# A change to a kernel

A Trainium2 kernel in Tile for eight cores. Each change is traced through the code before it is run; then its result is given, and at the end why.

## The inputs

From the reference program:

~~~python
kernel_name = 'mk_flamingo_gated_d1_seqx_r4_60c537'
~~~

The reference program's inputs, by name, type and shape, before any split over the cores:

~~~text
x: bfloat16 [4, 512, 256]
ctx_512: bfloat16 [4, 512, 128]
g_xattn: bfloat16 [1]
g_ffn: bfloat16 [1]
L0_xattn_Wk: bfloat16 [256, 256]
L0_xattn_bk: bfloat16 [256]
L0_xattn_Wq: bfloat16 [256, 256]
L0_xattn_bq: bfloat16 [256]
L0_xattn_Wv: bfloat16 [256, 256]
L0_xattn_bv: bfloat16 [256]
L0_xattn_Wck: bfloat16 [128, 256]
L0_xattn_bck: bfloat16 [256]
L0_xattn_Wcq: bfloat16 [256, 256]
L0_xattn_bcq: bfloat16 [256]
L0_xattn_Wcv: bfloat16 [128, 256]
L0_xattn_bcv: bfloat16 [256]
L0_xattn_Wp: bfloat16 [256, 256]
L0_xattn_bp: bfloat16 [256]
L0_ffn_Wg: bfloat16 [256, 8]
L0_ffn_Ws1: bfloat16 [256, 512]
L0_ffn_Ws3: bfloat16 [256, 512]
L0_ffn_Ws2: bfloat16 [512, 256]
L0_ffn_We1: bfloat16 [8, 256, 512]
L0_ffn_We3: bfloat16 [8, 256, 512]
L0_ffn_We2: bfloat16 [8, 512, 256]
~~~

## The kernel

This version passes the check below.

~~~python
from contextlib import ExitStack
import concourse.bass as bass
import concourse.tile as tile
from concourse import mybir
from concourse.masks import make_identity
BF = mybir.dt.bfloat16
HF = mybir.dt.float16
F32 = mybir.dt.float32
I32 = mybir.dt.int32
AF = mybir.ActivationFunctionType
OP = mybir.AluOpType
AX = mybir.AxisListType
ds = bass.ds
EPS = 1e-5
def input_shard_spec():
    return {
        "x": (("core_a", "core_b"), None, None),
        "ctx_512": (("core_a", "core_b"), None, None),
    }
def kernel(tc, ins, outs):
    nc = tc.nc
    x, ctx = ins["x"][:], ins["ctx_512"][:]
    out = outs[0][:]
    pid = nc.partition_id()
    par = pid % 2
    W = {k.replace("L0_xattn_", "").replace("L0_ffn_", ""): v[:] for k, v in ins.items()}
    with (
        tc.sbuf_pool(name="const", bufs=1) as cp,
        tc.sbuf_pool(name="work", bufs=1) as wp,
        tc.sbuf_pool(name="rot", bufs=3) as rp,
    ):
        def ctile(shape, dt, name):
            return cp.tile(shape, dt, name=name)
        stack = ExitStack()
        stack.enter_context(tc.manual_schedule())
        pp = stack.enter_context(tc.psum_pool(name="ps", bufs=1))
        def big(shape, dt, name):
            return pp.tile(shape, dt, name=name, tag="big", bufs=3)
        xs = ctile([128, 4, 256], BF, "xs")
        xv = x[0].rearrange("(j p) d -> p j d", p=128)
        cs = ctile([128, 4, 128], BF, "cs")
        nc.sync.dma_start(out=xs[:, 0:2], in_=xv[:, 0:2])
        nc.scalar.dma_start(out=xs[:, 2:4], in_=xv[:, 2:4])
        nc.sync.dma_start(out=cs[:], in_=ctx[0].rearrange("(j p) d -> p j d", p=128))
        def loadw(name, kt, n, eng):
            t = ctile([128, kt, n], BF, "w" + name)
            eng.dma_start(out=t[:], in_=W[name].rearrange("(k p) n -> p k n", p=128))
            return t
        wck = loadw("Wck", 1, 256, nc.scalar)
        wcv = loadw("Wcv", 1, 256, nc.scalar)
        wcq = loadw("Wcq", 2, 256, nc.sync)
        wq = loadw("Wq", 2, 256, nc.sync)
        wk = loadw("Wk", 2, 256, nc.sync)
        wv = loadw("Wv", 2, 256, nc.sync)
        xo = ctile([128, 2, 256], BF, "xo")
        xov = x[0].rearrange("(q s t p) d -> t s p q d", q=2, s=2, t=2, p=64)
        for s in range(2):
            nc.sync.dma_start(out=xo[64 * s:64 * s + 64], in_=xov[ds(par, 1), s].rearrange("t p q d -> (t p) q d"))
        wpj = loadw("Wp", 2, 256, nc.sync)
        wg = loadw("Wg", 2, 8, nc.sync)
        w1, w3, w2 = [None] * 9, [None] * 9, [None] * 9
        for e in range(9):
            if e == 0:
                s1, s3, s2 = W["Ws1"], W["Ws3"], W["Ws2"]
            else:
                s1, s3, s2 = W["We1"][e - 1], W["We3"][e - 1], W["We2"][e - 1]
            w1[e] = ctile([128, 2, 512], BF, f"w1_{e}")
            w3[e] = ctile([128, 2, 512], BF, f"w3_{e}")
            w2[e] = ctile([128, 4, 256], BF, f"w2_{e}")
            nc.sync.dma_start(out=w1[e][:], in_=s1.rearrange("(k p) n -> p k n", p=128))
            nc.sync.dma_start(out=w3[e][:], in_=s3.rearrange("(k p) n -> p k n", p=128))
            nc.sync.dma_start(out=w2[e][:], in_=s2.rearrange("(k p) n -> p k n", p=128))
        wz = ctile([128, 512], HF, "wz")
        nc.vector.memset(wz[:], 0.0)
        epst = ctile([128, 1], F32, "epst")
        nc.vector.memset(epst[:], EPS)
        dume = ctile([128, 1], F32, "dume")
        nc.scalar.activation(dume[:], epst[:], AF.Exp)
        mhalf = ctile([128, 4], F32, "mhalf")
        nc.vector.memset(mhalf[:], -0.5)
        ones_row = ctile([1, 256], HF, "ones_row")
        nc.vector.memset(ones_row[:], 1.0)
        identb = ctile([128, 128], BF, "identb")
        ident = ctile([128, 128], HF, "ident")
        for t in (identb, ident):
            nc.gpsimd.memset(t[:], 0.0)
            nc.gpsimd.affine_select(out=t[:], in_=t[:], compare_op=OP.not_equal, fill=1.0, base=0, pattern=[[-1, 128]], channel_multiplier=1)
        pm_i = ctile([128, 2], I32, "pm_i")
        nc.gpsimd.iota(pm_i[:], pattern=[[0, 2]], base=0, channel_multiplier=1)
        qcol = ctile([128, 2, 2], BF, "qcol")
        for i, n in enumerate(["bcq", "bq"]):
            nc.gpsimd.dma_start(out=qcol[:, i], in_=W[n].rearrange("(m p) -> p m", p=128), allow_slow_non_contiguous=True)
        va = wp.tile([128, 4, 16, 17], HF, name="va")
        vca = wp.tile([128, 4, 16, 17], HF, name="vca")
        nc.gpsimd.memset(vca[:, :, :, 16:17], 1.0)
        nc.gpsimd.memset(va[:, :, :, 16:17], 1.0)
        warm = pp.tile([128, 512], F32, name="warm", tag="acc1")
        def keep_warm(n):
            for _ in range(n):
                nc.tensor.matmul(warm[:], wz[:, 0:128], wz[:], start=True, stop=True)
        keep_warm(8)
        def ln_stats(src, n, tagp, tiles=False):
            st = wp.tile([128, n, 6], F32, name=tagp + "st")
            mv = wp.tile([128, n, 2], F32, name=tagp + "mv")
            ve = wp.tile([128, n], F32, name=tagp + "ve")
            rs = wp.tile([128, n], F32, name=tagp + "rs")
            for j in range(n):
                nc.vector.bn_stats(st[:, j], src[j] if tiles else src[:, j])
            for j in range(n):
                nc.vector.bn_aggr(mv[:, j], st[:, j])
            nc.vector.tensor_scalar(ve[:], mv[:, :, 1], EPS, None, op0=OP.add)
            nc.gpsimd.tensor_tensor(rs[:], ve[:], mhalf[:, 0:n], op=OP.pow)
            return mv, rs
        def ln_apply(dst, src, j, mv, rs, eng):
            eng.tensor_scalar(dst[:, j], src[:, j], mv[:, j, 0:1], rs[:, j:j + 1], op0=OP.subtract, op1=OP.mult)
        xn = wp.tile([128, 4, 256], HF, name="xn")
        xnT = wp.tile([128, 2, 4, 128], HF, name="xnT")
        cT = wp.tile([128, 4, 128], BF, name="cT")
        kT = wp.tile([128, 2, 512], HF, name="kT")
        kcT = wp.tile([128, 2, 512], HF, name="kcT")
        qm = wp.tile([128, 2, 2, 256], HF, name="qm")
        qcm = wp.tile([128, 2, 2, 256], HF, name="qcm")
        tpc = big([128, 4, 128], BF, "tpc")
        for j in range(4):
            nc.tensor.transpose(tpc[:, j], cs[:, j], identb[:])
        keep_warm(2)
        nc.scalar.copy(cT[:], tpc[:])
        pkc = big([128, 2, 512], F32, "pkc")
        for m in range(2):
            nc.tensor.matmul(pkc[:, m], wck[:, 0, 128 * m:128 * m + 128], cT[:].rearrange("p j t -> p (j t)"), start=True, stop=True)
        pmb = ctile([128, 2], I32, "pmb")
        nc.vector.tensor_scalar(pmb[:], pm_i[:], 4, 1, op0=OP.logical_shift_right, op1=OP.bitwise_and)
        pm = ctile([128, 2], F32, "pm")
        nc.vector.tensor_scalar(pm[:, 0:1], pmb[:, 0:1], 0.0, None, op0=OP.is_equal)
        nc.vector.tensor_scalar(pm[:, 1:2], pmb[:, 1:2], 1.0, None, op0=OP.is_equal)
        mv1, rs1 = ln_stats(xs, 4, "a")
        tri = ctile([128, 128], BF, "tri")
        nc.gpsimd.memset(tri[:], 1.0)
        nc.gpsimd.affine_select(out=tri[:], in_=tri[:], compare_op=OP.is_ge, fill=0.0, base=0, pattern=[[1, 128]], channel_multiplier=-1)
        mask = tri[:, ds(par * 64, 64)]
        podd = {kb: [wp.tile([128, 2, 2, 256], BF, name=f"pod{kb}{i}") for i in range(2)] for kb in (1, 3)}
        for kb in (1, 3):
            for i in range(2):
                nc.gpsimd.memset(podd[kb][i][:, :, :, 64 * kb - 64:64 * kb], 0.0)
        gcol = ctile([128, 2], BF, "gcol")
        nc.gpsimd.dma_start(out=gcol[:, 0:1], in_=W["g_xattn"].unsqueeze(0).to_broadcast([128, 1]), allow_slow_non_contiguous=True)
        nc.gpsimd.dma_start(out=gcol[:, 1:2], in_=W["g_ffn"].unsqueeze(0).to_broadcast([128, 1]), allow_slow_non_contiguous=True)
        bcol = ctile([128, 2, 2], BF, "bcol")
        for i, n in enumerate(["bv", "bcv"]):
            nc.gpsimd.dma_start(out=bcol[:, i, :], in_=W[n].rearrange("(m p) -> p m", p=128), allow_slow_non_contiguous=True)
        bprow = ctile([1, 256], BF, "bprow")
        nc.gpsimd.dma_start(out=bprow[:], in_=W["bp"].unsqueeze(0))
        nc.scalar.copy(kcT[:], pkc[:])
        pvc = big([128, 4, 256], F32, "pvc")
        for j in range(4):
            nc.tensor.matmul(pvc[:, j], cT[:, j], wcv[:, 0], start=True, stop=True)
        keep_warm(2)
        for j in range(4):
            ln_apply(xn, xs, j, mv1, rs1, nc.vector)
        for jj in range(2):
            tpx = pp.tile([128, 2, 2, 128], HF, name="tpx0", tag="acc0") if jj == 0 else big([128, 2, 2, 128], HF, "tpx1")
            for j in range(2):
                for k in range(2):
                    nc.tensor.transpose(tpx[:, k, j], xn[:, 2 * jj + j, 128 * k:128 * k + 128], ident[:])
            (nc.vector.tensor_copy if jj == 1 else nc.scalar.copy)(xnT[:, :, 2 * jj:2 * jj + 2], tpx[:])
        nc.scalar.copy(vca[:, 0:2, :, 0:16], pvc[:, 0:2].rearrange("p j (h d) -> p j h d", h=16))
        nc.scalar.copy(vca[:, 2:4, :, 0:16], pvc[:, 2:4].rearrange("p j (h d) -> p j h d", h=16))
        def qmm(w, bi, m, p):
            for k in range(2):
                nc.tensor.matmul(p, w[:, k, 128 * m:128 * m + 128], xnT[:, k, :, ds(par * 64, 64)], start=(k == 0), stop=(k == 1))
        def qevac(dst, bi, m, p):
            nc.vector.scalar_tensor_tensor(dst[:, :, m], p.unsqueeze(1).to_broadcast([128, 2, 256]), qcolf[:, bi, m:m + 1], pm[:].unsqueeze(2).to_broadcast([128, 2, 256]), op0=OP.add, op1=OP.mult)
        qcolf = ctile([128, 2, 2], F32, "qcolf")
        nc.vector.tensor_copy(qcolf[:], qcol[:])
        pqc = big([128, 2, 512], F32, "pqc")
        for m in range(2):
            qmm(wcq, 0, m, pqc[:, m, 0:256])
        pqs = pp.tile([128, 2, 256], F32, name="pqs", tag="acc1")
        for m in range(2):
            qmm(wq, 1, m, pqs[:, m])
        for m in range(2):
            qevac(qcm, 0, m, pqc[:, m, 0:256])
        tg = ctile([128, 2], F32, "tg")
        def kmm(m, k, p):
            nc.tensor.matmul(p, wk[:, k, 128 * m:128 * m + 128], xnT[:, k].rearrange("p j t -> p (j t)"), start=(k == 0), stop=(k == 1))
        pk0 = big([128, 512], F32, "pk0")
        for k in range(2):
            kmm(0, k, pk0[:])
        nc.scalar.copy(kT[:, 0], pk0[:])
        late = {}
        def kproj1(k):
            if k == 0:
                late["k"] = pp.tile([128, 512], F32, name="pk1", tag="acc1")
            kmm(1, k, late["k"][:])
            if k == 1:
                nc.vector.tensor_copy(kT[:, 1], late["k"][:])
        def vproj(j):
            if j % 2 == 0:
                late["v"] = pp.tile([128, 2, 256], F32, name="pv", tag="acc1")
            p = late["v"]
            for k in range(2):
                nc.tensor.matmul(p[:, j % 2], xnT[:, k, j], wv[:, k], start=(k == 0), stop=(k == 1))
            if j % 2:
                nc.vector.tensor_copy(va[:, j - 1:j + 1, :, 0:16], p[:].rearrange("p j (h d) -> p j h d", h=16))
        for m in range(2):
            qevac(qm, 1, m, pqs[:, m])
        hooks = {i: [] for i in range(33)}
        for j in range(4):
            hooks[j].append(lambda j=j: vproj(j))
        for k in range(2):
            hooks[17 + k].append(lambda k=k: kproj1(k))
        yc = wp.tile([128, 2, 2, 2, 128], HF, name="yc")
        rall = wp.tile([128, 4, 2, 8], F32, name="rall")
        steps = [(m, ty, kb, gp) for m in range(2) for ty in range(2) for kb in range(4) for gp in range(2)]
        scs, accs = {}, {}
        def scores(i):
            m, ty, kb, gp = steps[i]
            lo = 64 * kb if ty == 1 else 0
            n = 256 - lo
            sc = scs[i] = big([128, 2, 512], F32, "sc")
            kk, qq = (kcT, qcm) if ty == 0 else (kT, qm)
            for pr in range(2):
                for g in range(2):
                    r0 = 32 * (2 * gp + g)
                    nc.tensor.matmul(sc[:, g, pr * n:pr * n + n], kk[r0:r0 + 32, m, 128 * kb:128 * kb + 128], qq[r0:r0 + 32, pr, m, lo:256], start=(pr == 0), stop=(pr == 1), skip_group_check=True)
        def softmax_pv(i):
            m, ty, kb, gp = steps[i]
            lo = 64 * kb if ty == 1 else 0
            n = 256 - lo
            sc = scs.pop(i)
            if kb == 0 and gp == 0:
                acc = accs[ty] = pp.tile([128, 2, 8, 17], F32, name=f"acc{ty}", tag=f"acc{ty}")
                nc.tensor.matmul(acc[:].rearrange("p a b c -> p (a b c)"), ident[:], wz[:, 0:272], start=True, stop=False, skip_group_check=True)
            acc = accs[ty]
            if ty == 1 and kb % 2:
                P = podd[kb][gp]
            else:
                P = rp.tile([128, 2, 2, 256], BF, name="P", bufs=4)
            nc.scalar.activation(P[:, :, :, lo:256], sc[:, :, 0:2 * n].rearrange("p g (r q) -> p g r q", r=2), AF.Exp, scale=0.25)
            if ty == 1:
                pd = P[:, :, :, lo:lo + 64].rearrange("p g r q -> p (g r) q")
                nc.vector.tensor_tensor(pd, pd, mask.unsqueeze(1).to_broadcast([128, 4, 64]), op=OP.mult)
            for g in range(2):
                for pr in range(2):
                    hh = (2 * gp + g) * 2 + pr
                    vv = (vca if ty == 0 else va)[:, kb, 8 * m + hh, :]
                    for qt in range(lo // 128, 2):
                        nc.tensor.matmul(acc[:, qt, hh, :], P[:, g, pr, 128 * qt:128 * qt + 128], vv, start=False, stop=(kb == 3), skip_group_check=True)
        def normalise(m, ty):
            acc = accs[ty]
            r = rall[:, 2 * m + ty]
            nc.vector.reciprocal(r, acc[:, :, :, 16])
            yv = yc[:, m, ty].rearrange("p q (a b) -> p q a b", a=8)
            nc.vector.tensor_tensor(yv, acc[:, :, :, 0:16], r.unsqueeze(3).to_broadcast([128, 2, 8, 16]), op=OP.mult)
        yT = wp.tile([128, 2, 256], HF, name="yT")
        def ytmm(p, m, ty, qt, first, last):
            nc.tensor.matmul(p, yc[:, m, ty, qt], ident[:], start=first, stop=last, skip_group_check=True)
        def ytrans0():
            t = pp.tile([128, 2, 128], F32, name="ty", tag="acc1")
            for qt in range(2):
                for ty in range(2):
                    ytmm(t[:, qt], 0, ty, qt, ty == 0, ty == 1)
            nc.vector.tensor_copy(yT[:, 0].rearrange("p (a b) -> p a b", a=2), t[:])
        def proj_start(qt):
            po[qt] = pp.tile([128, 256], F32, name="po0", tag="acc0") if qt == 0 else big([128, 256], F32, "po1")
            nc.tensor.matmul(po[qt][:], identb[:], xo[:, qt], start=True, stop=False)
        def proj(qt, m):
            nc.tensor.matmul(po[qt][:], yT[:, m, 128 * qt:128 * qt + 128], wps[:, m], start=False, stop=(m == 1))
        def ytrans1(qt):
            t1[qt] = big([128, 128], F32, f"ty{qt}")
            ytmm(t1[qt][:], 1, 0, qt, True, False)
        po, t1 = {}, {}
        brow = wp.tile([1, 256], HF, name="brow")
        bvs = ctile([128, 2], HF, "bvs")
        wps = ctile([128, 2, 256], HF, "wps")
        tf3 = ctile([128, 1], F32, "tf3")
        def hook_g():
            nc.scalar.activation(tg[:], gcol[:], AF.Exp, scale=2.0)
            nc.vector.tensor_scalar(tg[:], tg[:], 1.0, None, op0=OP.add)
            nc.vector.reciprocal(tg[:], tg[:])
            nc.vector.tensor_scalar(tg[:], tg[:], -2.0, 1.0, op0=OP.mult, op1=OP.add)
            nc.vector.tensor_scalar(tf3[:], tg[:, 1:2], 1.0 / 3.0, None, op0=OP.mult)
            nc.gpsimd.tensor_scalar(wps[:], wpj[:], tg[:, 0:1], None, op0=OP.mult)
            nc.vector.tensor_tensor(bvs[:], bcol[:, 0], bcol[:, 1], op=OP.add)
        def hook_b():
            pb = pp.tile([1, 256], F32, name="pb", tag="acc1")
            for k in range(2):
                nc.tensor.matmul(pb[:], bvs[:, k:k + 1], wps[:, k], start=(k == 0), stop=(k == 1))
            nc.vector.scalar_tensor_tensor(brow[:], bprow[:], tg[0:1, 0:1], pb[:], op0=OP.mult, op1=OP.add)
        hooks[10].append(lambda: normalise(0, 0))
        hooks[12].append(hook_g)
        hooks[16].append(lambda: normalise(0, 1))
        hooks[20].append(ytrans0)
        hooks[22].append(hook_b)
        hooks[26].append(lambda: normalise(1, 0))
        hooks[27].append(lambda: proj_start(0))
        hooks[28].append(lambda: proj(0, 0))
        hooks[30].append(lambda: proj_start(1))
        hooks[30].append(lambda: proj(1, 0))
        hooks[31].append(lambda: ytrans1(0))
        scores(0)
        scores(1)
        for i in range(32):
            if i + 2 < 32:
                scores(i + 2)
            for hk in hooks[i]:
                hk()
            softmax_pv(i)
        x1 = wp.tile([128, 2, 256], F32, name="x1")
        xn2 = wp.tile([128, 2, 256], HF, name="xn2")
        xT2 = wp.tile([128, 2, 256], HF, name="xT2")
        gw = wp.tile([128, 2, 8], F32, name="gw")
        nc.scalar.activation(dume[:], epst[:], AF.Silu)
        ytrans1(1)
        for qt in range(2):
            nc.tensor.matmul(po[qt][:], ones_row[:, 0:128], brow[:], start=False, stop=False)
        r = rall[:, 3]
        nc.vector.reciprocal(r, accs[1][:, :, :, 16])
        for qt in range(2):
            yv = yc[:, 1, 1, qt].rearrange("p (a b) -> p a b", a=8)
            nc.vector.tensor_tensor(yv, accs[1][:, qt, :, 0:16], r[:, qt].unsqueeze(2).to_broadcast([128, 8, 16]), op=OP.mult)
        for qt in range(2):
            ytmm(t1[qt][:], 1, 1, qt, False, True)
            (nc.scalar.copy if qt else nc.vector.tensor_copy)(yT[:, 1, 128 * qt:128 * qt + 128], t1[qt][:])
        for qt in range(2):
            proj(qt, 1)
        warm2 = pp.tile([128, 512], F32, name="warm2", tag="acc1")
        for _ in range(4):
            nc.tensor.matmul(warm2[:], wz[:, 0:128], wz[:], start=True, stop=True)
        mv2, rs2 = ln_stats([po[0][:], po[1][:]], 2, "b", True)
        tx = [big([128, 2, 128], HF, f"tx{i}") for i in range(2)]
        nb2 = wp.tile([128, 1], F32, name="nb2")
        nc.vector.scalar_tensor_tensor(nb2[:], mv2[:, 1, 0:1], -1.0, rs2[:, 1:2], op0=OP.mult, op1=OP.mult)
        nc.vector.tensor_scalar(xn2[:, 0], po[0][:], mv2[:, 0, 0:1], rs2[:, 0:1], op0=OP.subtract, op1=OP.mult)
        nc.scalar.activation(xn2[:, 1], po[1][:], AF.Identity, scale=rs2[:, 1:2], bias=nb2[:])
        for qt in range(2):
            for k in range(2):
                nc.tensor.transpose(tx[qt][:, k], xn2[:, qt, 128 * k:128 * k + 128], ident[:])
        nc.vector.tensor_copy(xT2[:, :, 0:128], tx[0][:])
        nc.scalar.copy(xT2[:, :, 128:256], tx[1][:])
        pg = big([128, 2, 8], F32, "pg")
        for qt in range(2):
            for k in range(2):
                nc.tensor.matmul(pg[:, qt], xT2[:, k, 128 * qt:128 * qt + 128], wg[:, k], start=(k == 0), stop=(k == 1))
        sg = wp.tile([128, 2, 8], F32, name="sg")
        nc.scalar.activation(sg[:], pg[:], AF.Tanh, scale=0.5)
        for qt in range(2):
            nc.scalar.copy(x1[:, qt], po[qt][:])
        nc.vector.tensor_scalar(sg[:], sg[:], 0.5, 0.5, op0=OP.mult, op1=OP.add)
        for qt in range(2):
            t8 = wp.tile([128, 8], F32, name=f"t8{qt}")
            nc.vector.max(t8[:], sg[:, qt])
            msk = wp.tile([128, 8], F32, name=f"msk{qt}")
            nc.vector.tensor_scalar(msk[:], sg[:, qt], t8[:, 1:2], None, op0=OP.is_ge)
            nc.vector.tensor_tensor(msk[:], msk[:], sg[:, qt], op=OP.mult)
            sm = wp.tile([128, 1], F32, name=f"sm{qt}")
            nc.vector.tensor_tensor(sm[:], t8[:, 0:1], t8[:, 1:2], op=OP.add)
            nc.vector.reciprocal(sm[:], sm[:])
            nc.vector.tensor_scalar(gw[:, qt], msk[:], sm[:], None, op0=OP.mult)
        stack.close()
        accm = wp.tile([128, 2, 256], F32, name="accm")
        with tc.psum_pool(name="ps4", bufs=2) as pp:
            for e in range(9):
                h = rp.tile([128, 4, 256], HF, name="h")
                for c2 in range(2):
                    p1 = pp.tile([128, 2, 256], F32, name="p1")
                    p3 = pp.tile([128, 2, 256], F32, name="p3")
                    for ci in range(2):
                        c = 2 * c2 + ci
                        for k in range(2):
                            nc.tensor.matmul(p1[:, ci], w1[e][:, k, 128 * c:128 * c + 128], xT2[:, k], start=(k == 0), stop=(k == 1))
                    for ci in range(2):
                        c = 2 * c2 + ci
                        for k in range(2):
                            nc.tensor.matmul(p3[:, ci], w3[e][:, k, 128 * c:128 * c + 128], xT2[:, k], start=(k == 0), stop=(k == 1))
                    s = rp.tile([128, 2, 256], F32, name="s")
                    nc.scalar.activation(s[:], p1[:], AF.Silu)
                    nc.vector.tensor_tensor(h[:, 2 * c2:2 * c2 + 2], s[:], p3[:], op=OP.mult)
                p2 = pp.tile([128, 2, 256], F32, name="p2")
                for qt in range(2):
                    for c in range(4):
                        nc.tensor.matmul(p2[:, qt], h[:, c, 128 * qt:128 * qt + 128], w2[e][:, c], start=(c == 0), stop=(c == 3))
                if e == 0:
                    nc.vector.tensor_copy(accm[:], p2[:])
                else:
                    for qt in range(2):
                        nc.vector.scalar_tensor_tensor(accm[:, qt], p2[:, qt], gw[:, qt, e - 1:e], accm[:, qt], op0=OP.mult, op1=OP.add)
        mine = wp.tile([128, 512], BF, name="mine")
        nc.vector.scalar_tensor_tensor(mine[:], accm[:].rearrange("p a b -> p (a b)"), tf3[:], x1[:].rearrange("p a b -> p (a b)"), op0=OP.mult, op1=OP.add)
        every = wp.tile([128, 8, 512], BF, name="every")
        with tc.collective(replica_groups=[list(range(8))], shared_outs=[every[:]], sems=1) as cc:
            (recv,) = cc.sems
            cc.remote_dma_broadcast_einops(every[:], mine[:], remote_sem=recv, repeat="R p f -> S p R f")
            cc.wait_inc(recv, 16, acquire=[every[:]])
        ov = out.rearrange("b (q s t p) d -> s t p b q d", q=2, s=2, t=2, p=64)
        ev = every[:].rearrange("p (b t) (q d) -> p t b q d", t=2, q=2)
        engs = [nc.sync, nc.scalar]
        for s in range(2):
            for t in range(2):
                for q in range(2):
                    engs[t].dma_start(out=ov[s, t, :, :, q], in_=ev[64 * s:64 * s + 64, t, :, q])
~~~

## The check

Each version is built for the chip and then run in the instruction-level simulator with its race detector on. The run must end, and the outputs must be finite and agree with the reference within bounds. A version can fail by a data race, a semaphore race, a deadlock, NaN or inf, wrong values, a read of memory that it has not written, or a refusal by the build. The simulator fills memory that was never written with NaN and refuses most reads of bytes that still belong to an earlier tile. Tile gives a tile its slot at its first write; tiles of one tag take their slots in the order in which the code first writes them, while other ready work may be reordered; a deadlock over slots is found when the kernel is built.

## Change 1, to the kernel above

~~~diff
--- before.py
+++ after.py
@@ -1,7 +1,8 @@
 from contextlib import ExitStack
 import concourse.bass as bass
 import concourse.tile as tile
-from concourse import mybir
+from concourse import dve_ops, mybir
+from concourse.expressions import RuntimeValue
 from concourse.masks import make_identity
 BF = mybir.dt.bfloat16
 HF = mybir.dt.float16
@@ -33,7 +34,8 @@
             return cp.tile(shape, dt, name=name)
         stack = ExitStack()
         stack.enter_context(tc.manual_schedule())
-        pp = stack.enter_context(tc.psum_pool(name="ps", bufs=1))
+        ppool = ExitStack()
+        pp = ppool.enter_context(tc.psum_pool(name="ps", bufs=1))
         def big(shape, dt, name):
             return pp.tile(shape, dt, name=name, tag="big", bufs=3)
         xs = ctile([128, 4, 256], BF, "xs")
@@ -53,9 +55,7 @@
         wk = loadw("Wk", 2, 256, nc.sync)
         wv = loadw("Wv", 2, 256, nc.sync)
         xo = ctile([128, 2, 256], BF, "xo")
-        xov = x[0].rearrange("(q s t p) d -> t s p q d", q=2, s=2, t=2, p=64)
-        for s in range(2):
-            nc.sync.dma_start(out=xo[64 * s:64 * s + 64], in_=xov[ds(par, 1), s].rearrange("t p q d -> (t p) q d"))
+        nc.sync.dma_start(out=xo[:], in_=x[0].rearrange("(q p t) d -> t p q d", q=2, t=2)[ds(par, 1)].rearrange("t p q d -> (t p) q d"))
         wpj = loadw("Wp", 2, 256, nc.sync)
         wg = loadw("Wg", 2, 8, nc.sync)
         w1, w3, w2 = [None] * 9, [None] * 9, [None] * 9
@@ -99,7 +99,7 @@
             for _ in range(n):
                 nc.tensor.matmul(warm[:], wz[:, 0:128], wz[:], start=True, stop=True)
         keep_warm(8)
-        def ln_stats(src, n, tagp, tiles=False):
+        def ln_stats(src, n, tagp, tiles=False, wp=wp):
             st = wp.tile([128, n, 6], F32, name=tagp + "st")
             mv = wp.tile([128, n, 2], F32, name=tagp + "mv")
             ve = wp.tile([128, n], F32, name=tagp + "ve")
@@ -137,11 +137,22 @@
         tri = ctile([128, 128], BF, "tri")
         nc.gpsimd.memset(tri[:], 1.0)
         nc.gpsimd.affine_select(out=tri[:], in_=tri[:], compare_op=OP.is_ge, fill=0.0, base=0, pattern=[[1, 128]], channel_multiplier=-1)
-        mask = tri[:, ds(par * 64, 64)]
+        mask = tri[:].rearrange("k (q t) -> k t q", t=2)[:, ds(par, 1), :]
         podd = {kb: [wp.tile([128, 2, 2, 256], BF, name=f"pod{kb}{i}") for i in range(2)] for kb in (1, 3)}
         for kb in (1, 3):
             for i in range(2):
                 nc.gpsimd.memset(podd[kb][i][:, :, :, 64 * kb - 64:64 * kb], 0.0)
+        ustr = ctile([128, 128], HF, "ustr")
+        nc.gpsimd.memset(ustr[:], 1.0)
+        nc.gpsimd.affine_select(out=ustr[:], in_=ustr[:], compare_op=OP.is_gt, fill=0.0, base=0, pattern=[[1, 128]], channel_multiplier=-1)
+        ones_sq = ctile([128, 128], HF, "ones_sq")
+        nc.gpsimd.memset(ones_sq[:], 1.0)
+        iotaf = ctile([128, 513], HF, "iotaf")
+        nc.gpsimd.iota(iotaf[:], pattern=[[1, 513]], base=0, channel_multiplier=0, allow_small_or_imprecise_dtypes=True)
+        iota8 = ctile([128, 8], F32, "iota8")
+        nc.gpsimd.iota(iota8[:], pattern=[[1, 8]], base=0, channel_multiplier=0, allow_small_or_imprecise_dtypes=True)
+        ones8 = ctile([128, 8], F32, "ones8")
+        nc.gpsimd.memset(ones8[:], 1.0)
         gcol = ctile([128, 2], BF, "gcol")
         nc.gpsimd.dma_start(out=gcol[:, 0:1], in_=W["g_xattn"].unsqueeze(0).to_broadcast([128, 1]), allow_slow_non_contiguous=True)
         nc.gpsimd.dma_start(out=gcol[:, 1:2], in_=W["g_ffn"].unsqueeze(0).to_broadcast([128, 1]), allow_slow_non_contiguous=True)
@@ -167,7 +178,7 @@
         nc.scalar.copy(vca[:, 2:4, :, 0:16], pvc[:, 2:4].rearrange("p j (h d) -> p j h d", h=16))
         def qmm(w, bi, m, p):
             for k in range(2):
-                nc.tensor.matmul(p, w[:, k, 128 * m:128 * m + 128], xnT[:, k, :, ds(par * 64, 64)], start=(k == 0), stop=(k == 1))
+                nc.tensor.matmul(p, w[:, k, 128 * m:128 * m + 128], xnT[:, k].rearrange("p j (i t) -> p t (j i)", t=2)[:, ds(par, 1), :], start=(k == 0), stop=(k == 1))
         def qevac(dst, bi, m, p):
             nc.vector.scalar_tensor_tensor(dst[:, :, m], p.unsqueeze(1).to_broadcast([128, 2, 256]), qcolf[:, bi, m:m + 1], pm[:].unsqueeze(2).to_broadcast([128, 2, 256]), op0=OP.add, op1=OP.mult)
         qcolf = ctile([128, 2, 2], F32, "qcolf")
@@ -209,6 +220,237 @@
             hooks[j].append(lambda j=j: vproj(j))
         for k in range(2):
             hooks[17 + k].append(lambda k=k: kproj1(k))
+        cni = wp.tile([1, 8], I32, name="cni")
+        ofi = wp.tile([1, 8], I32, name="ofi")
+        def shape_loader(eng):
+            nm = eng.engine.name
+            regs = [eng.alloc_register(f"cnt{nm}{i}") for i in range(8)]
+            one = eng.alloc_register(f"one{nm}")
+            eng.reg_mov(one, 1)
+            sh = [eng.shape_register(i) for i in range(8)]
+            two = []
+            if eng is nc.scalar:
+                st, nn = eng.alloc_register("st256"), eng.alloc_register("n2")
+                eng.reg_mov(st, 256)
+                eng.reg_mov(nn, 2)
+                two = [(st, nn)]
+            def load(i):
+                eng.load(regs[i:i + 4], cni[0:1, i:i + 4])
+                for r in range(i, i + 4):
+                    eng.move_shape([sh[r]], [[(one, regs[r])] + two])
+            return sh, load
+        psh, pload = shape_loader(nc.tensor)
+        vsh, vload = shape_loader(nc.vector)
+        ash, aload = shape_loader(nc.scalar)
+        aofr = [nc.scalar.alloc_register(f"yoff{i}") for i in range(8)]
+        aof = [RuntimeValue.of_register_unchecked(r, min_val=0, max_val=512) for r in aofr]
+        lmin = wp.tile([1, 1], F32, name="lmin")
+        flag = wp.tile([1, 1], I32, name="flag")
+        okg = wp.tile([128, 64], F32, name="okg")
+        okl = wp.tile([128, 64], F32, name="okl")
+        okh = wp.tile([128, 64], HF, name="okh")
+        state = {}
+        def ffn(po, big, close_psum, scope, sp, mine, fast):
+            x1 = sp.tile([128, 2, 256], F32, name="x1")
+            xn2 = sp.tile([128, 2, 256], HF, name="xn2")
+            xT2 = sp.tile([128, 2, 256], HF, name="xT2")
+            mv2, rs2 = ln_stats([po[0][:], po[1][:]], 2, "b", True, sp)
+            tx = [big([128, 2, 128], HF, f"tx{i}") for i in range(2)]
+            nb2 = sp.tile([128, 1], F32, name="nb2")
+            nc.vector.scalar_tensor_tensor(nb2[:], mv2[:, 1, 0:1], -1.0, rs2[:, 1:2], op0=OP.mult, op1=OP.mult)
+            nc.vector.tensor_scalar(xn2[:, 0], po[0][:], mv2[:, 0, 0:1], rs2[:, 0:1], op0=OP.subtract, op1=OP.mult)
+            nc.scalar.activation(xn2[:, 1], po[1][:], AF.Identity, scale=rs2[:, 1:2], bias=nb2[:])
+            for qt in range(2):
+                for k in range(2):
+                    nc.tensor.transpose(tx[qt][:, k], xn2[:, qt, 128 * k:128 * k + 128], ident[:])
+            nc.vector.tensor_copy(xT2[:, :, 0:128], tx[0][:])
+            nc.scalar.copy(xT2[:, :, 128:256], tx[1][:])
+            pg = big([128, 2, 8], F32, "pg")
+            for qt in range(2):
+                for k in range(2):
+                    nc.tensor.matmul(pg[:, qt], xT2[:, k, 128 * qt:128 * qt + 128], wg[:, k], start=(k == 0), stop=(k == 1))
+            for qt in range(2):
+                nc.scalar.copy(x1[:, qt], po[qt][:])
+            lg = sp.tile([128, 2, 8], F32, name="lg")
+            t8 = sp.tile([128, 2, 8], F32, name="t8")
+            ix = sp.tile([128, 2, 8], mybir.dt.uint32, name="ix")
+            oh = sp.tile([128, 2, 2, 8], HF, name="oh")
+            mk = sp.tile([128, 2, 8], HF, name="mk")
+            rm = sp.tile([128, 2, 8], F32, name="rm")
+            nc.vector.tensor_copy(lg[:], pg[:])
+            for qt in range(2):
+                nc.vector.max(t8[:, qt], lg[:, qt])
+            for qt in range(2):
+                nc.vector.max_index(ix[:, qt], t8[:, qt], lg[:, qt])
+            nc.vector.tensor_tensor(oh[:], ix[:, :, 0:2].unsqueeze(3).to_broadcast([128, 2, 2, 8]), iota8[:].unsqueeze(1).unsqueeze(1).to_broadcast([128, 2, 2, 8]), op=OP.is_equal)
+            nc.vector.tensor_tensor(mk[:], oh[:, :, 0], oh[:, :, 1], op=OP.add)
+            close_psum()
+            pm_ = scope.enter_context(tc.psum_pool(name="psm", bufs=1, reuse_waits="tile"))
+            def bank(shape, dt, name, tag, bufs=1):
+                return pm_.tile(shape, dt, name=name, tag=tag, bufs=bufs)
+            def gate_up(e, xg, c2, sr):
+                p1 = bank([128, 2, 256], F32, "p1", "p1", 2)
+                p3 = bank([128, 2, 256], F32, "p3", "p3", 2)
+                dyn = (lambda ap: ap) if sr is None else (lambda ap: ap.shape_from_register(sr))
+                for p, w in ((p1, w1[e]), (p3, w3[e])):
+                    for ci in range(2):
+                        c = 2 * c2 + ci
+                        for k in range(2):
+                            nc.tensor.matmul(dyn(p[:, ci]), w[:, k, 128 * c:128 * c + 128], dyn(xg[:, k]), start=(k == 0), stop=(k == 1), skip_group_check=True)
+                return p1, p3
+            def act_mul(e, c2, p1, p3, h):
+                s = rp.tile([128, 2, 256], F32, name="s", bufs=3)
+                ho = h[:, 2 * c2:2 * c2 + 2]
+                if e == 0:
+                    nc.scalar.activation(s[:], p1[:], AF.Silu)
+                    nc.vector.tensor_tensor(ho, s[:], p3[:], op=OP.mult)
+                else:
+                    a, v = ash[e - 1], vsh[e - 1]
+                    nc.scalar.activation(s[:].shape_from_register(a), p1[:].shape_from_register(a), AF.Silu)
+                    for ci in range(2):
+                        nc.vector.custom_op(dve_ops.TENSOR_MUL_SAT, out=ho[:, ci].shape_from_register(v), in0=s[:, ci].shape_from_register(v), in1=p3[:, ci].shape_from_register(v), s0=3.0e38, s1=-3.0e38)
+            oneh, xgs, hs = {}, {}, {}
+            def onehot(e):
+                if e >= 8:
+                    return
+                P = oneh[e] = rp.tile([128, 2, 256], BF, name="ohe", bufs=4)
+                for qt in range(2):
+                    nc.vector.tensor_scalar(P[:, qt], iotaf[:, 1:257], rm[:, qt, e:e + 1], None, op0=OP.is_equal)
+            def gather(e):
+                if e >= 8:
+                    return
+                p = bank([128, 2, 256], F32, "pxg", "xg", 2)
+                P = oneh.pop(e)
+                for k in range(2):
+                    for qt in range(2):
+                        nc.tensor.matmul(p[:, k].shape_from_register(psh[e]), xn2[:, qt, 128 * k:128 * k + 128], P[:, qt].shape_from_register(psh[e]), start=(qt == 0), stop=(qt == 1), skip_group_check=True)
+                xgs[e] = p
+            def xg_evac(e):
+                if e >= 8:
+                    return
+                p = xgs[e]
+                xg = xgs[e] = rp.tile([128, 2, 256], BF, name="xg", bufs=4)
+                for k in range(2):
+                    nc.vector.tensor_copy(xg[:, k].shape_from_register(vsh[e]), p[:, k].shape_from_register(vsh[e]))
+            h0 = sp.tile([128, 4, 256], HF, name="h0")
+            g0 = gate_up(0, xT2, 0, None)
+            rk = bank([128, 88], F32, "rk", "xg", 2)
+            nc.tensor.matmul(rk[:, 0:8], ustr[:], mk[:, 0], start=True, stop=True)
+            nc.tensor.matmul(rk[:, 8:16], ustr[:], mk[:, 1], start=True, stop=False)
+            nc.tensor.matmul(rk[:, 8:16], ones_sq[:], mk[:, 0], start=False, stop=True)
+            nc.tensor.matmul(rk[:, 16:24], ones_sq[:], mk[:, 0], start=True, stop=False)
+            nc.tensor.matmul(rk[:, 16:24], ones_sq[:], mk[:, 1], start=False, stop=True)
+            nc.tensor.matmul(rk[0:1, 24:88], ones_sq[:, 0:1], okh[:], start=True, stop=True)
+            g1 = gate_up(0, xT2, 1, None)
+            act_mul(0, 0, *g0, h0)
+            nc.vector.scalar_tensor_tensor(rm[:], rk[:, 0:16].rearrange("p (q e) -> p q e", q=2), 1.0, mk[:], op0=OP.add, op1=OP.mult)
+            nc.vector.tensor_scalar(cni[:], rk[0:1, 16:24], 1.0, None, op0=OP.max)
+            onehot(0)
+            rks = sp.tile([128, 88], F32, name="rks")
+            nc.vector.tensor_copy(rks[:], rk[:])
+            vload(0)
+            pload(0)
+            p2s = [bank([128, 2, 256], F32, f"p2{i}", f"p2{i}") for i in range(2)]
+            for i in range(2):
+                nc.tensor.matmul(p2s[i][:], wz[:, 0:128], wz[:], start=True, stop=True, skip_group_check=True)
+            act_mul(0, 1, *g1, h0)
+            aload(0)
+            onehot(1)
+            gather(0)
+            xg_evac(0)
+            onehot(2)
+            gather(1)
+            xg_evac(1)
+            vload(4)
+            pload(4)
+            onehot(3)
+            inc = sp.tile([128, 8], F32, name="inc")
+            go = sp.tile([128, 2, 8], F32, name="go")
+            pr = sp.tile([128, 2, 2, 8], F32, name="pr")
+            sl = sp.tile([128, 2, 2], F32, name="sl")
+            sg = sp.tile([128, 2, 2], F32, name="sg")
+            sm = sp.tile([128, 2], F32, name="sm")
+            nc.scalar.activation(sg[:], t8[:, :, 0:2], AF.Tanh, scale=0.5)
+            g = nc.gpsimd
+            nc.vector.tensor_tensor_scan(inc[:], ones8[:], rks[:, 16:24], 0.0, OP.mult, OP.add)
+            g.tensor_tensor(inc[:], inc[:], rks[:, 16:24], op=OP.subtract)
+            g.tensor_copy(ofi[:], inc[0:1])
+            g.tensor_tensor(go[:], rks[:, 0:16].rearrange("p (q e) -> p q e", q=2), inc[:].unsqueeze(1).to_broadcast([128, 2, 8]), op=OP.add)
+            g.tensor_tensor(pr[:], oh[:], go[:].unsqueeze(2).to_broadcast([128, 2, 2, 8]), op=OP.mult)
+            Pw = sp.tile([128, 2, 2, 512], HF, name="Pw")
+            PwT = sp.tile([128, 4, 256], HF, name="PwT")
+            def slots(i):
+                if i == 0:
+                    nc.vector.tensor_reduce(sl[:], pr[:], axis=AX.X, op=OP.add)
+                    nc.vector.tensor_scalar(sg[:], sg[:], 0.5, 0.5, op0=OP.mult, op1=OP.add)
+                    nc.vector.tensor_tensor(sm[:], sg[:, :, 0], sg[:, :, 1], op=OP.add)
+                    nc.vector.reciprocal(sm[:], sm[:])
+                    nc.vector.tensor_tensor(sg[:], sg[:], sm[:].unsqueeze(2).to_broadcast([128, 2, 2]), op=OP.mult)
+                elif i < 5:
+                    qt, k = divmod(i - 1, 2)
+                    nc.vector.tensor_scalar(Pw[:, qt, k], iotaf[:, 0:512], sl[:, qt, k:k + 1], sg[:, qt, k:k + 1], op0=OP.is_equal, op1=OP.mult)
+                    if k == 1:
+                        g.tensor_tensor(Pw[:, qt, 0], Pw[:, qt, 0], Pw[:, qt, 1], op=OP.add)
+                elif i == 5:
+                    nc.vector.tensor_reduce(lmin[:], rks[0:1, 24:88], axis=AX.X, op=OP.min)
+                    nc.vector.tensor_scalar(flag[:], lmin[:], 127.5, None, op0=OP.is_lt)
+                elif i == 6 and fast:
+                    state["unsafe"] = nc.values_load(flag[:])
+            ycomp = sp.tile([128, 2, 768], HF, name="ycomp")
+            def down(e):
+                h = hs.pop(e)
+                for d in range(2):
+                    p2 = p2s[(e + d) % 2 if e == 7 else e % 2]
+                    for c in range(4):
+                        nc.tensor.matmul(p2[:, d].shape_from_register(psh[e]), w2[e + 1][:, c, 128 * d:128 * d + 128], h[:, c].shape_from_register(psh[e]), start=(c == 0), stop=(c == 3), skip_group_check=True)
+                    if e == 7:
+                        nc.scalar.copy(ycomp[:, d, ds(aof[e], 256)], p2[:, d])
+                if e < 7:
+                    nc.scalar.copy(ycomp[:, :, ds(aof[e], 256)], p2[:])
+            for e in range(8):
+                h = hs[e] = rp.tile([128, 4, 256], BF, name="h")
+                xg = xgs.pop(e)
+                for c2 in range(2):
+                    gu = gate_up(e + 1, xg, c2, psh[e])
+                    act_mul(e + 1, c2, *gu, h)
+                    if c2 == 0:
+                        gather(e + 2)
+                        xg_evac(e + 2)
+                        if e == 0:
+                            aload(4)
+                            for i in range(0, 8, 4):
+                                nc.scalar.load(aofr[i:i + 4], ofi[0:1, i:i + 4])
+                onehot(e + 4)
+                slots(e)
+                if e > 0:
+                    down(e - 1)
+                if e == 6:
+                    ptw = bank([128, 4, 256], HF, "ptw", "xg", 2)
+                    for b in range(4):
+                        for qt in range(2):
+                            nc.tensor.transpose(ptw[:, b, 128 * qt:128 * qt + 128], Pw[:, qt, 0, 128 * b:128 * b + 128], ident[:])
+                    nc.vector.tensor_copy(PwT[:], ptw[:])
+            pout = [bank([128, 256], F32, f"pout{qt}", "xg", 2) for qt in range(2)]
+            for qt in range(2):
+                nc.tensor.matmul(pout[qt][:], wz[:, 0:128], wz[:, 0:256], start=True, stop=False, skip_group_check=True)
+            def shared_down(qt):
+                for c in range(4):
+                    nc.tensor.matmul(pout[qt][:], h0[:, c, 128 * qt:128 * qt + 128], w2[0][:, c], start=False, stop=False, skip_group_check=True)
+            shared_down(0)
+            down(7)
+            shared_down(1)
+            ysl = sp.tile([128, 2, 4, 128], HF, name="ysl")
+            for d in range(2):
+                pty = bank([128, 4, 128], HF, "pty", "p1", 2)
+                for b in range(4):
+                    nc.tensor.transpose(pty[:, b], ycomp[:, d, 128 * b:128 * b + 128], ident[:])
+                nc.vector.tensor_copy(ysl[:, d], pty[:])
+            for d in range(2):
+                for qt in range(2):
+                    for b in range(4):
+                        nc.tensor.matmul(pout[qt][:, 128 * d:128 * d + 128], PwT[:, b, 128 * qt:128 * qt + 128], ysl[:, d, b], start=False, stop=(b == 3), skip_group_check=True)
+            for qt in range(2):
+                nc.vector.scalar_tensor_tensor(mine[qt][:], pout[qt][:], tf3[:], x1[:, qt], op0=OP.mult, op1=OP.add)
         yc = wp.tile([128, 2, 2, 2, 128], HF, name="yc")
         rall = wp.tile([128, 4, 2, 8], F32, name="rall")
         steps = [(m, ty, kb, gp) for m in range(2) for ty in range(2) for kb in range(4) for gp in range(2)]
@@ -239,7 +481,7 @@
             nc.scalar.activation(P[:, :, :, lo:256], sc[:, :, 0:2 * n].rearrange("p g (r q) -> p g r q", r=2), AF.Exp, scale=0.25)
             if ty == 1:
                 pd = P[:, :, :, lo:lo + 64].rearrange("p g r q -> p (g r) q")
-                nc.vector.tensor_tensor(pd, pd, mask.unsqueeze(1).to_broadcast([128, 4, 64]), op=OP.mult)
+                nc.vector.tensor_tensor(pd, pd, mask.to_broadcast([128, 4, 64]), op=OP.mult)
             for g in range(2):
                 for pr in range(2):
                     hh = (2 * gp + g) * 2 + pr
@@ -306,10 +548,6 @@
             for hk in hooks[i]:
                 hk()
             softmax_pv(i)
-        x1 = wp.tile([128, 2, 256], F32, name="x1")
-        xn2 = wp.tile([128, 2, 256], HF, name="xn2")
-        xT2 = wp.tile([128, 2, 256], HF, name="xT2")
-        gw = wp.tile([128, 2, 8], F32, name="gw")
         nc.scalar.activation(dume[:], epst[:], AF.Silu)
         ytrans1(1)
         for qt in range(2):
@@ -325,77 +563,82 @@
         for qt in range(2):
             proj(qt, 1)
         warm2 = pp.tile([128, 512], F32, name="warm2", tag="acc1")
-        for _ in range(4):
-            nc.tensor.matmul(warm2[:], wz[:, 0:128], wz[:], start=True, stop=True)
-        mv2, rs2 = ln_stats([po[0][:], po[1][:]], 2, "b", True)
-        tx = [big([128, 2, 128], HF, f"tx{i}") for i in range(2)]
-        nb2 = wp.tile([128, 1], F32, name="nb2")
-        nc.vector.scalar_tensor_tensor(nb2[:], mv2[:, 1, 0:1], -1.0, rs2[:, 1:2], op0=OP.mult, op1=OP.mult)
-        nc.vector.tensor_scalar(xn2[:, 0], po[0][:], mv2[:, 0, 0:1], rs2[:, 0:1], op0=OP.subtract, op1=OP.mult)
-        nc.scalar.activation(xn2[:, 1], po[1][:], AF.Identity, scale=rs2[:, 1:2], bias=nb2[:])
-        for qt in range(2):
-            for k in range(2):
-                nc.tensor.transpose(tx[qt][:, k], xn2[:, qt, 128 * k:128 * k + 128], ident[:])
-        nc.vector.tensor_copy(xT2[:, :, 0:128], tx[0][:])
-        nc.scalar.copy(xT2[:, :, 128:256], tx[1][:])
-        pg = big([128, 2, 8], F32, "pg")
-        for qt in range(2):
-            for k in range(2):
-                nc.tensor.matmul(pg[:, qt], xT2[:, k, 128 * qt:128 * qt + 128], wg[:, k], start=(k == 0), stop=(k == 1))
-        sg = wp.tile([128, 2, 8], F32, name="sg")
-        nc.scalar.activation(sg[:], pg[:], AF.Tanh, scale=0.5)
-        for qt in range(2):
-            nc.scalar.copy(x1[:, qt], po[qt][:])
-        nc.vector.tensor_scalar(sg[:], sg[:], 0.5, 0.5, op0=OP.mult, op1=OP.add)
-        for qt in range(2):
-            t8 = wp.tile([128, 8], F32, name=f"t8{qt}")
-            nc.vector.max(t8[:], sg[:, qt])
-            msk = wp.tile([128, 8], F32, name=f"msk{qt}")
-            nc.vector.tensor_scalar(msk[:], sg[:, qt], t8[:, 1:2], None, op0=OP.is_ge)
-            nc.vector.tensor_tensor(msk[:], msk[:], sg[:, qt], op=OP.mult)
-            sm = wp.tile([128, 1], F32, name=f"sm{qt}")
-            nc.vector.tensor_tensor(sm[:], t8[:, 0:1], t8[:, 1:2], op=OP.add)
-            nc.vector.reciprocal(sm[:], sm[:])
-            nc.vector.tensor_scalar(gw[:, qt], msk[:], sm[:], None, op0=OP.mult)
+        def keep_warm2(n):
+            for _ in range(n):
+                nc.tensor.matmul(warm2[:], wz[:, 0:128], wz[:], start=True, stop=True)
+        keep_warm2(6)
+        rf = rall[:].rearrange("p a b c -> p (a b c)")
+        nc.gpsimd.tensor_scalar(okg[:], rf, 1e-20, None, op0=OP.is_ge)
+        nc.gpsimd.tensor_scalar(okl[:], rf, 1e20, None, op0=OP.is_le)
+        nc.gpsimd.tensor_tensor(okh[:], okg[:], okl[:], op=OP.mult)
+        mine = [wp.tile([128, 256], BF, name=f"mine{qt}") for qt in range(2)]
+        with ExitStack() as scope:
+            ffn(po, big, ppool.close, scope, wp, mine, True)
+        with tc.If(state["unsafe"] > 0, preferred_fallthrough_block=False), ExitStack() as scope:
+            sp = scope.enter_context(tc.sbuf_pool(name="slow", bufs=1))
+            pool2 = ExitStack()
+            ps = pool2.enter_context(tc.psum_pool(name="pslow", bufs=1))
+            pv2 = sp.tile([128, 2], F32, name="pv2")
+            nc.gpsimd.iota(pv2[:], pattern=[[1, 2]], base=0, channel_multiplier=0, allow_small_or_imprecise_dtypes=True)
+            see, hid = [], []
+            for qt in range(2):
+                ik = sp.tile([128, 512], F32, name=f"ik{qt}")
+                nc.gpsimd.iota(ik[:], pattern=[[1, 512]], base=-256 * qt, channel_multiplier=-2, allow_small_or_imprecise_dtypes=True)
+                c = sp.tile([128, 512], F32, name=f"see{qt}")
+                d = sp.tile([128, 512], F32, name=f"hid{qt}")
+                nc.vector.tensor_scalar(c[:], ik[:], pv2[:, ds(par, 1)], None, op0=OP.is_le)
+                nc.vector.tensor_scalar(d[:], c[:], 1.0, 1e30, op0=OP.subtract, op1=OP.mult)
+                see.append(c)
+                hid.append(d)
+            for ty in range(2):
+                kk, qq, vv = (kcT, qcm, vca) if ty == 0 else (kT, qm, va)
+                for m in range(2):
+                    for hh in range(8):
+                        r0, prt = 32 * (hh // 2), hh % 2
+                        for qt in range(2):
+                            sc = ps.tile([128, 512], F32, name="sc", bufs=2)
+                            nc.tensor.matmul(sc[:], qq[r0:r0 + 32, prt, m, 128 * qt:128 * qt + 128], kk[r0:r0 + 32, m, :], start=True, stop=True)
+                            src = sc
+                            if ty == 1:
+                                src = rp.tile([128, 512], F32, name="ssc", bufs=2)
+                                nc.vector.tensor_tensor(src[:], sc[:], see[qt][:], op=OP.mult)
+                                nc.vector.tensor_tensor(src[:], src[:], hid[qt][:], op=OP.add)
+                            mx = rp.tile([128, 1], F32, name="mx", bufs=2)
+                            nc.vector.tensor_reduce(mx[:], src[:], axis=AX.X, op=OP.max)
+                            nc.vector.tensor_scalar(mx[:], mx[:], -0.25, None, op0=OP.mult)
+                            pe = rp.tile([128, 512], BF, name="pe", bufs=2)
+                            nc.scalar.activation(pe[:], src[:], AF.Exp, scale=0.25, bias=mx[:])
+                            pt = ps.tile([128, 4, 128], BF, name="pt", bufs=2)
+                            for kb in range(4):
+                                nc.tensor.transpose(pt[:, kb], pe[:, 128 * kb:128 * kb + 128], identb[:])
+                            pts = rp.tile([128, 4, 128], BF, name="pts", bufs=2)
+                            nc.vector.tensor_copy(pts[:], pt[:])
+                            ac = ps.tile([128, 17], F32, name="ac", bufs=2)
+                            for kb in range(4):
+                                nc.tensor.matmul(ac[:], pts[:, kb], vv[:, kb, 8 * m + hh, :], start=(kb == 0), stop=(kb == 3))
+                            rr = rp.tile([128, 1], F32, name="rr", bufs=2)
+                            nc.vector.reciprocal(rr[:], ac[:, 16:17])
+                            nc.vector.tensor_scalar(yc[:, m, ty, qt, 16 * hh:16 * hh + 16], ac[:, 0:16], rr[:], None, op0=OP.mult)
+            po2 = [ps.tile([128, 256], F32, name=f"po{qt}", tag=("sc", "pt")[qt], bufs=2) for qt in range(2)]
+            for m in range(2):
+                t = ps.tile([128, 2, 128], F32, name="ty", tag="ac", bufs=2)
+                for qt in range(2):
+                    for ty in range(2):
+                        ytmm(t[:, qt], m, ty, qt, ty == 0, ty == 1)
+                nc.vector.tensor_copy(yT[:, m].rearrange("p (a b) -> p a b", a=2), t[:])
+            for qt in range(2):
+                nc.tensor.matmul(po2[qt][:], identb[:], xo[:, qt], start=True, stop=False)
+                nc.tensor.matmul(po2[qt][:], ones_row[:, 0:128], brow[:], start=False, stop=False)
+                for m in range(2):
+                    nc.tensor.matmul(po2[qt][:], yT[:, m, 128 * qt:128 * qt + 128], wps[:, m], start=False, stop=(m == 1))
+            ffn(po2, lambda shape, dt, name: ps.tile(shape, dt, name=name, tag="ac", bufs=2), pool2.close, scope, sp, mine, False)
         stack.close()
-        accm = wp.tile([128, 2, 256], F32, name="accm")
-        with tc.psum_pool(name="ps4", bufs=2) as pp:
-            for e in range(9):
-                h = rp.tile([128, 4, 256], HF, name="h")
-                for c2 in range(2):
-                    p1 = pp.tile([128, 2, 256], F32, name="p1")
-                    p3 = pp.tile([128, 2, 256], F32, name="p3")
-                    for ci in range(2):
-                        c = 2 * c2 + ci
-                        for k in range(2):
-                            nc.tensor.matmul(p1[:, ci], w1[e][:, k, 128 * c:128 * c + 128], xT2[:, k], start=(k == 0), stop=(k == 1))
-                    for ci in range(2):
-                        c = 2 * c2 + ci
-                        for k in range(2):
-                            nc.tensor.matmul(p3[:, ci], w3[e][:, k, 128 * c:128 * c + 128], xT2[:, k], start=(k == 0), stop=(k == 1))
-                    s = rp.tile([128, 2, 256], F32, name="s")
-                    nc.scalar.activation(s[:], p1[:], AF.Silu)
-                    nc.vector.tensor_tensor(h[:, 2 * c2:2 * c2 + 2], s[:], p3[:], op=OP.mult)
-                p2 = pp.tile([128, 2, 256], F32, name="p2")
-                for qt in range(2):
-                    for c in range(4):
-                        nc.tensor.matmul(p2[:, qt], h[:, c, 128 * qt:128 * qt + 128], w2[e][:, c], start=(c == 0), stop=(c == 3))
-                if e == 0:
-                    nc.vector.tensor_copy(accm[:], p2[:])
-                else:
-                    for qt in range(2):
-                        nc.vector.scalar_tensor_tensor(accm[:, qt], p2[:, qt], gw[:, qt, e - 1:e], accm[:, qt], op0=OP.mult, op1=OP.add)
-        mine = wp.tile([128, 512], BF, name="mine")
-        nc.vector.scalar_tensor_tensor(mine[:], accm[:].rearrange("p a b -> p (a b)"), tf3[:], x1[:].rearrange("p a b -> p (a b)"), op0=OP.mult, op1=OP.add)
-        every = wp.tile([128, 8, 512], BF, name="every")
-        with tc.collective(replica_groups=[list(range(8))], shared_outs=[every[:]], sems=1) as cc:
-            (recv,) = cc.sems
-            cc.remote_dma_broadcast_einops(every[:], mine[:], remote_sem=recv, repeat="R p f -> S p R f")
-            cc.wait_inc(recv, 16, acquire=[every[:]])
-        ov = out.rearrange("b (q s t p) d -> s t p b q d", q=2, s=2, t=2, p=64)
-        ev = every[:].rearrange("p (b t) (q d) -> p t b q d", t=2, q=2)
-        engs = [nc.sync, nc.scalar]
-        for s in range(2):
-            for t in range(2):
-                for q in range(2):
-                    engs[t].dma_start(out=ov[s, t, :, :, q], in_=ev[64 * s:64 * s + 64, t, :, q])
+        every = [wp.tile([128, 8, 256], BF, name=f"every{q}") for q in range(2)]
+        with tc.collective(replica_groups=[list(range(8))], shared_outs=[every[0][:], every[1][:]], sems=2) as cc:
+            for q in range(2):
+                cc.remote_dma_broadcast_einops(every[q][:], mine[q][:], remote_sem=cc.sems[q], repeat="R p f -> S p R f")
+            for q in range(2):
+                cc.wait_inc(cc.sems[q], 16, acquire=[every[q][:]])
+        ov = out.rearrange("b (q p t) d -> q p b (t d)", q=2, t=2)
+        for q, eng in ((0, nc.sync), (1, nc.scalar)):
+            eng.dma_start(out=ov[q], in_=every[q][:].rearrange("p (b t) d -> p b (t d)", t=2))
~~~

### Trace

1. Hunks in order.
 - Imports; `pp` moves to its own stack `ppool`.
 - `xo` becomes one DMA over `"(q p t) d -> t p q d"`; `mask` and the `qmm` operand move to stride-2 token selection.
 - `ln_stats` takes a pool argument.
 - New constants: `ustr`, `ones_sq`, `iotaf`, `iota8`, `ones8`.
 - Register loaders over `cni`, offsets `ofi`, and the helper `ffn`. `ffn` has PSUM pool `psm` with tags `p1`(2), `p3`(2), `xg`(2), `p20`, `p21`, and sparse expert work with register shapes.
 - The tail calls `ffn` once, then a slow path under `tc.If`. The broadcast is split into two halves with two semaphores, and the output DMAs are two.

2. Token mapping. Query index `qi = 64j + i` selects token `128j + 2i + par = 2*qi + par`. The `xo` view gives token `256q + 2p + par` at partition p, slot q; with `qi = 128q + p` these agree. For par=1, first query: token 1; middle `qi`=130: token 261, q=1, p=2; last `qi`=255: token 511, q=1, p=127. The mask column for local query i is column `2i+par` of `tri`, which keeps key k when k ≤ 2i+par. Its shape [128,1,64] broadcasts to [128,4,64]. The output view `"b (q p t) d -> q p b (t d)"` places core 2b+t at the same tokens. The mapping is consistent.

3. PSUM space. Pool `ps` holds three 2-bank `big` slots plus `acc0` and `acc1`: 8 banks. It is closed by `close_psum()` before `psm` opens with 2+2+2+1+1 = 8 banks. It fits exactly, and every `psm` slot lies where an earlier `ps` tile was written.

4. Could register shapes leave operands unwritten? `gate_up` writes n columns per `ci`; `act_mul` reads n columns of `p1` with the scalar shape (step 256 count 2, step 1 count n). `s`, `h` and `xg` are written and read with the same n, because all three engines load `cni`. `vload(0)`, `pload(0)` and `aload(0)` come before the first use of e=0, and the second halves are loaded before index 4. The float maximum with 1 keeps n at least 1. No operand is short.

5. Could `ycomp` columns stay unwritten? Each `down(e)` copies 256 columns at offset `aof[e]`. For counts summing to 512, expert 0 starts at 0, each next one starts at the previous end, and expert 7 covers from its start to beyond 511. The largest end is 512+256 = 768, the tile's width. Columns past n in `p2s` were written with zeros by `nc.tensor.matmul(p2s[i][:], wz[:, 0:128], wz[:], start=True, ...)`, so those full-width reads meet this tile's own bytes.

6. Rotation. `ohe` has 4 buffers: 0..3 are live before the loop, `gather(0)`, `gather(1)` and then `gather(2)` consume three of them, and `onehot(4)` reuses slot 0. At e=3, `gather(5)` precedes `onehot(7)`. At e=5, `gather(7)` is the last, and calls for e≥8 return. Tag `xg` goes `rk`, pxg0, pxg1, ..., `ptw`, `pout0`, `pout1`; each predecessor's last reader is issued before its successor but one. No cycle appears.

7. The `rk` tile, [128, 88] F32 in one `xg` bank. The writes are:
 - `rk[:, 0:8]` with `ustr[:]`: 128 partitions.
 - `rk[:, 8:16]` and `rk[:, 16:24]`: 128 partitions, each group finished before the next `start=True`, so clearing the bank's bits does no harm.
 - `nc.tensor.matmul(rk[0:1, 24:88], ones_sq[:, 0:1], okh[:], start=True, stop=True)`: the stationary operand has one column, so the output is partition 0 only.

 The reads are `rk[:, 0:16]` for `rm`, `rk[0:1, 16:24]` for `cni`, and `nc.vector.tensor_copy(rks[:], rk[:])`. Does the last one stay inside what was written? It reads 128 partitions × 88 columns. Partitions 1..127 of columns 24..87 (bytes 96..351 of the row) have no writer under the name `rk`.

8. Could something close this? The Trainium skill's PSUM page says that on a written quadrant's inactive partitions the written bit is set while the data is untouched; a one-partition matmul therefore puts no data on partitions 1..31, and quadrants 32..127 are not touched at all. No memset or `wz` matmul covers `rk`, unlike `p2s` and `pout`. By step 3 the bank held a `ps` tile, so those bytes belong to an earlier tile. That later uses are clean (`rks[0:1, 24:88]`, `rks[:, 16:24]`, `rks[:, 0:16]`) does not matter to the copy itself, which reads them unconditionally on every core in the fast `ffn`.

9. Remaining places. `scalar_tensor_tensor` for `rm` and the custom multiply each take one PSUM input, and the GpSimd instructions read `rks`, not PSUM. `ln_stats` in the slow path writes its own `sp` tiles. `iotaf` holds integers up to 512, exact in fp16. Each broadcast half has its own semaphore and its own 16-count wait. `okh` is computed from `rall`, all four rows of which are written before it. Nothing there fails earlier.

10. Weighing. The copy of all of `rk` into `rks` is certain on every schedule and comes early in the new FFN, ahead of expert results. The forecast is a refused read of another tile's bytes. The residual doubt is whether the simulator tracks bytes by partition.

Verdict before the run: it reads memory that it has not written, or goes out of bounds (chance of passing: 22 in 100).

### Result

The version read memory that it had not written, or went out of bounds.

~~~text
concourse.bass_interp.WorkerFailure: Worker process crashed during simulation: 1 (exit code 1), 2 (exit code 1), 3 (exit code 1), 4 (exit code 1), 5 (exit code 1), 6 (exit code 1), 7 (exit code 1), 8 (exit code 1)
Worker 1 raised RuntimeError: Attempt to read data for psum tensor rk_960 (id: 61) accessed memory that's potentially conflicting with
- sc_832 (line 40, id: 50)
(The other workers' errors are in this exception's `raised`, and on stderr.)
~~~

## Trying a fix

Steps 7 and 8 found it: `rk_960` (id 61) is the tile `rk`, and `sc_832` (line 40, id 50) is the earlier score tile in its bank. Giving the `okh` matmul all 128 columns of `ones_sq` writes every element that `rks` copies.

~~~diff
--- before.py
+++ after.py
@@ -341,5 +341,5 @@
             nc.tensor.matmul(rk[:, 16:24], ones_sq[:], mk[:, 0], start=True, stop=False)
             nc.tensor.matmul(rk[:, 16:24], ones_sq[:], mk[:, 1], start=False, stop=True)
-            nc.tensor.matmul(rk[0:1, 24:88], ones_sq[:, 0:1], okh[:], start=True, stop=True)
+            nc.tensor.matmul(rk[:, 24:88], ones_sq[:], okh[:], start=True, stop=True)
             g1 = gate_up(0, xT2, 1, None)
             act_mul(0, 0, *g0, h0)
~~~

The five column groups of `rk`, 0:8, 8:16, 16:24 and 24:88 with its accumulating partners, now cover 128 partitions by 88 columns before the copy. Row 0 keeps the same sums, so `lmin` and `flag` keep their values. No tile, bank or count is added. The remaining risk is a later fault in the register-shaped experts or in the slow path that the early stop hid. Chance of passing: 81 in 100.

The patched version passed the check.

The run confirms the cure of the refused read of `rk`: the bytes are now written, so more than the check changes (not run on a chip). No overlap and no part of the change is given up. The check found no other fault; its printed result does not say whether the slow path was taken. The forecast's "five column groups" is wrong: 0:8, 8:16, 16:24 and 24:88 are four. That row 0 keeps its sums follows from the code, not from the pass alone.

## Why change 1 failed

The deciding rule is the check's: most reads of bytes still belonging to an earlier tile are refused, the copy of `rk` into `rks` among them, whether or not the value is used. Before the change the comparable whole-tile read, of `pg[:]`, followed matmuls that wrote all 128 partitions of it. On a chip only stale words would be copied: later code reads just `rks[0:1, 24:88]`, `rks[:, 16:24]` and `rks[:, 0:16]`.

The trace in hindsight. The forecast was right, decided by steps 7 and 8. Two side statements are false. Step 6, "0..3 are live before the loop": `gather(0)` and `gather(1)` are already issued there, so at loop entry only one-hots 2 and 3 remain unconsumed, and the loop consumes them from `gather(2)` on. Step 5, "to beyond 511": expert 7's 256 columns reach at least 511, and exactly 511 when its count is 256; all columns read later are still covered. The result settles step 10's doubt: a write on partition 0 did not cover the other partitions of the same columns, and the patched version, which writes them, passed.

To carry over. When several matmuls pack results into one PSUM tile and a single copy evacuates the whole tile, compare each matmul's output partitions, not only its columns, with what the copy reads, especially where the bank was reused from a closed pool.
